# A change to a kernel

A Trainium2 kernel in raw Bass. Each change is traced through the code before it is run; then its result is given, and at the end why.

## The inputs

From the reference program:

~~~python
kernel_name = 'mk_vit_tower_d1_tok_img768_r4_f3a22c'
~~~

The reference program's inputs, by name, type and shape:

~~~text
x: float32 [8, 3, 96, 96]
L0_tok_w: float32 [192, 3, 8, 8]
L0_tok_b: float32 [192]
L0_attn_W_in: float32 [192, 902]
L0_attn_conv_w: float32 [512, 4]
L0_attn_conv_b: float32 [512]
L0_attn_dt_bias: float32 [6]
L0_attn_A_log: float32 [6]
L0_attn_D: float32 [6]
L0_attn_norm_w: float32 [384]
L0_attn_W_out: float32 [384, 192]
L0_ffn_ln1_w: float32 [192]
L0_ffn_ln1_b: float32 [192]
L0_ffn_ln2_w: float32 [192]
L0_ffn_ln2_b: float32 [192]
L0_ffn_attn_qkv_w: float32 [192, 576]
L0_ffn_attn_qkv_b: float32 [576]
L0_ffn_attn_proj_w: float32 [192, 192]
L0_ffn_attn_proj_b: float32 [192]
L0_ffn_w_g: float32 [192, 8]
L0_ffn_exp_fc_w: float32 [8, 192, 768]
L0_ffn_exp_fc_b: float32 [8, 1, 768]
L0_ffn_exp_proj_w: float32 [8, 768, 192]
L0_ffn_exp_proj_b: float32 [8, 1, 192]
~~~

## The kernel

This version passes the check below. Parts that the changes do not touch are left out, as marked.

~~~python
from contextlib import ExitStack
import concourse.bass as bass
from concourse import mybir
ALU = mybir.AluOpType
ACT = mybir.ActivationFunctionType
F32 = mybir.dt.float32
BF16 = mybir.dt.bfloat16
I32 = mybir.dt.int32
AX = mybir.AxisListType
IMAGES = 8
CHANNELS, SIDE, PATCH = 3, 96, 8
GRID = SIDE // PATCH
TOKENS = GRID * GRID
T = TOKENS // 2
TILES = 2 * IMAGES
D = 192
HALF = D // 2
NTOK = IMAGES * TOKENS
D_INNER = 2 * D
HEADS, HEAD = 6, 64
STATE = 64
NCH = (D_INNER + 2 * STATE) // 128
TAPS = 4
D_PROJ = 2 * D_INNER + 2 * STATE + HEADS
AHEADS, AHEAD = 12, 16
PAD = 32
GROUPS = AHEADS // 4
EXPERTS = 8
CAP = 360
CHUNK = CAP // 3
FF = 4 * D
FT = FF // 128
ROW = D + EXPERTS + 1
GATE0, TOKCOL = D, D + EXPERTS
SLOTS = EXPERTS * CAP
OUT_OF_RANGE = 8192.0
EPS = 1e-5
QMAX = 127.0
MAGIC = 12582912.0
assert CAP == int(2 * 1.25 * NTOK // EXPERTS) and CAP % 2 == 0 and NTOK == TILES * T
def tower(nc, a, out):
    with ExitStack() as ctx:
        def sb(name, shape, dt=F32):
            return ctx.enter_context(nc.sbuf_tensor(name, shape, dt))
        def over(arena, at, shape, dt=F32):
            names = "abcdef"[:len(shape) - 1]
            size = 1
            for n in shape[1:]:
                size *= n
            end = at + (size if dt == F32 else size // 2)
            view = arena[0:shape[0], at:end]
            if dt != F32:
                view = view.bitcast(dt)
            return view.rearrange(f"p ({' '.join(names)}) -> p {' '.join(names)}", **dict(zip(names, shape[1:]))), end
        def sem(name):
            return ctx.enter_context(nc.semaphore(name))
        xslots = nc.dram_tensor("xslots", [SLOTS, ROW], F32, kind="Internal").ap()
        ysum = nc.dram_tensor("ysum", [NTOK + CAP, D], F32, kind="Internal").ap()
        ps = ctx.enter_context(nc.psum_tensor("ps", [128, 8, 512], F32))
# ... lines 60 to 62 left out
        probs, n = over(arena_p, 0, [T, GROUPS, 4, 3, T])
        probsT, _ = over(arena_p, n, [T, GROUPS, 4, 3, T])
# ... lines 65 to 77 left out
        xd, _ = over(arena_q, 0, [T, TILES, ROW])
        ident = sb("ident", [128, 128])
        identb = sb("identb", [128, 128], BF16)
        r_le_t = sb("r_le_t", [T, T], BF16)
        r_gt_s = sb("r_gt_s", [T, T], BF16)
        r_lt_t = sb("r_lt_t", [T, T], BF16)
        onesb = sb("onesb", [T, T], BF16)
        onecol = sb("onecol", [128, 1])
        sumrow = sb("sumrow", [128, 128])
        causal = sb("causal", [T, 3, T])
        maskneg = sb("maskneg", [T, 3, T], BF16)
        minus_half = sb("minus_half", [T, TILES])
        revw = sb("revw", [T, TILES, EXPERTS])
        restart = sb("restart", [T, EXPERTS * 2 * TILES])
        win = sb("win", [HALF, 2, D_PROJ])
# ... lines 93 to 106 left out
        vb = sb("vb", [T, D])
# ... lines 108 to 152 left out
        cbm = sb("cbm", [T, 3, T])
        yg = sb("yg", [128, 3, TOKENS])
        ysq = sb("ysq", [128, 3, TOKENS])
        msq = sb("msq", [T, 2])
        rms = sb("rms", [T, 2])
        xh = sb("xh", [T, 2, 2, D])
        xT = sb("xT", [HALF, 2, TOKENS])
        qs = sb("qs", [128, GROUPS, TOKENS])
        ks = sb("ks", [128, GROUPS, TOKENS])
        vaug = sb("vaug", [T, 2, AHEADS, PAD])
        smax = sb("smax", [T, 3, 4, 2])
        rden = sb("rden", [128, GROUPS, TOKENS])
        pvs = yg
        att = ysq
        x1 = sb("x1", [T, 2, D])
        xh2 = sb("xh2", [T, 2, D])
        x2 = sb("x2", [T, 2, D])
        x2T = sb("x2T", [HALF, 2, TOKENS])
        base = sb("base", [T, 2, D])
        lg = sb("lg", [T, TILES, EXPERTS])
        top = sb("top", [T, 2, TILES])
# ... lines 174 to 180 left out
        before = sb("before", [T, EXPERTS, 2 * TILES])
# ... lines 182 to 193 left out
        fill = sb("fill", [CHUNK, 3, ROW])
# ... lines 195 to 261 left out
        s_xT = sem("s_xT")
        s_q1 = sem("s_q1")
        s_k1 = sem("s_k1")
        s_q2 = sem("s_q2")
        s_k2 = sem("s_k2")
        s_v = sem("s_v")
        s_vaug = sem("s_vaug")
        s_s = sem("s_s")
        s_sub = sem("s_sub")
        s_exp = sem("s_exp")
        s_pT = sem("s_pT")
        s_pTe = sem("s_pTe")
        s_pv = sem("s_pv")
        s_ao = sem("s_ao")
        s_pvs = sem("s_pvs")
        s_sel = sem("s_sel")
        s_pr = sem("s_pr")
        s_x1 = sem("s_x1")
        s_base = sem("s_base")
        s_based = sem("s_based")
        s_var2 = sem("s_var2")
        s_rstd2 = sem("s_rstd2")
# ... lines 284 to 287 left out
        s_lgp = sem("s_lgp")
        s_lg = sem("s_lg")
        s_ln_step = sem("s_ln_step")
        s_max_step = sem("s_max_step")
        s_x1_step = sem("s_x1_step")
        s_ao_step = sem("s_ao_step")
        s_hot = sem("s_hot")
        s_pre = sem("s_pre")
        s_slot = sem("s_slot")
        s_pd = sem("s_pd")
        s_pe = sem("s_pe")
        s_gate = sem("s_gate")
        s_r_step = sem("s_r_step")
# ... lines 301 to 317 left out
        s_ex = [sem("s_ex0"), sem("s_ex1")]
        def bc(ap, n):
            return ap.unsqueeze(len(ap.shape)).to_broadcast(list(ap.shape) + [n])
        def bc_at(ap, at, n):
            v = ap.unsqueeze(at)
            s = list(v.shape)
            s[at] = n
            return v.to_broadcast(s)
        def imgs(t, i):
            return t[:, bass.ds(i * 2, 2), :]
        def tile(t, i, j):
            return t[:, bass.ds(i * 2 + j, 1), :].rearrange("t o d -> t (o d)")
        def run_slots(eng, slot):
            slot(0, 0, True, False)
            with eng.Fori(1, IMAGES - 2, 2) as i:
                slot(i, 1, False, False)
                slot(i + 1, 0, False, False)
            slot(7, 1, False, True)
        class Chain:
            def __init__(self, eng, s, i, per):
                self.eng, self.s, self.i, self.per, self.n = eng, s, i, per, 0
            def __call__(self, ins):
                self.n += 1
                ins.then_inc(self.s, 1)
                self.eng.wait_ge(self.s, self.i * self.per + self.n)
            def close(self):
                assert self.n == self.per, (self.n, self.per)
        block = ctx.enter_context(nc.Block())
        NPAR, NPART = 6, 14
        @block.sync
        def _(sp):
            def load(dst, src, s):
                sp.dma_start(dst, src).then_inc(s, 16)
# ... lines 351 to 372 left out
            def load_weights(e, p):
                load(fcw[:, p, :, :], a["L0_ffn_exp_fc_w"][e].rearrange("(c p) f -> p c f", p=HALF), s_ew[p])
                load(pjw[:, p, :, :], a["L0_ffn_exp_proj_w"][e].rearrange("(f p) d -> p f d", p=128), s_ew[p])
# ... lines 376 to 386 left out
            def load_rows(e, p):
                load(xs[:, p, :, :], xslots[bass.ds(e * CAP, CAP), :].rearrange("(c p) n -> p c n", p=CHUNK), s_ex[p])
# ... lines 389 to 404 left out
        def _(act):
            def load(dst, src, s):
                act.dma_start(dst, src).then_inc(s, 16)
            act_f = nc.scalar.activation
            for c in range(2):
                load(xin[:, c, NTOK // 2:], a["patches"][c * HALF:(c + 1) * HALF, NTOK // 2:], s_x)
            load(win_tok[:], a["patch_w"].rearrange("(c p) d -> p c d", p=HALF), s_w)
            for dst, name in ((tokb, "L0_tok_b"), (dtb, "L0_attn_dt_bias"), (alog, "L0_attn_A_log"),
                              (ln2w, "L0_ffn_ln2_w"), (ln2b, "L0_ffn_ln2_b"), (projb, "L0_ffn_attn_proj_b")):
                load(dst[:], a[name].rearrange("(o d) -> o d", o=1).to_broadcast(list(dst.shape)), s_w)
            act.wait_ge(s_w, 16 * 7)
            act_f(aexp[:], alog[:], ACT.Exp).then_inc(s_aexp, 1)
            act.wait_ge(s_rnd, 1)
            act_f(wqT[:].rearrange("p c k -> p (c k)"), rndw[:], ACT.Copy, bias=-MAGIC)
            act_f(xqT[:].rearrange("p c t -> p (c t)"), rnd, ACT.Copy, bias=-MAGIC).then_inc(s_q, 1)
            for b in range(IMAGES):
                act.wait_ge(s_hnT, b + 1)
                act_f(hnT[:, :, b * TOKENS:(b + 1) * TOKENS],
                      ps[0:HALF, b % 2, 0:2 * TOKENS].rearrange("k (c t) -> k c t", c=2), ACT.Copy).then_inc(s_hnTe, 1)
            act.wait_ge(s_dtT, 1)
            act_f(dtT[:].rearrange("h (n t) -> h n t", n=3), ps[0:HEADS, 2:5, 0:NTOK // 3], ACT.Copy).then_inc(s_dtTe, 1)
            act.wait_ge(s_dabs, 1)
            act_f(dexp[:], dabs[:], ACT.Exp, scale=-1.0).then_inc(s_dexp, 1)
            act.wait_ge(s_donep, 1)
            act_f(dlog[:], donep[:], ACT.Ln).then_inc(s_dlog, 1)
            def square(m):
                act.wait_ge(s_yg, m + 1)
                act_f(ysq[:], yg[:], ACT.Square).then_inc(s_ysq, 1)
            def ssm_slot(i, p, first, last):
                act.wait_ge(s_proj, i * 3 + 2)
                act.wait_ge(s_conv, i)
                act_f(xpad[:, 0:3, TAPS - 1:], ps[:, 1, 0:3 * TOKENS].rearrange("k (c t) -> k c t", c=3), ACT.Copy)
                act_f(xpad[:, 3, TAPS - 1:], ps[:, 2, 0:TOKENS], ACT.Copy).then_inc(s_xpad, 1)
                act.wait_ge(s_seg, i + 1)
                act.wait_ge(s_mix, i)
                act_f(decay[:].rearrange("s k h t -> s k (h t)"), ps[0:T, 5:8, 0:HEADS * T], ACT.Exp).then_inc(s_decay, 1)
                if not first:
                    square(i - 1)
                act.wait_ge(s_proj, i * 3 + 3)
                act_f(sz[:, p, :, :].rearrange("k c t -> k (c t)"), ps[:, 0, 0:3 * TOKENS], ACT.Silu).then_inc(s_z, 1)
                act.wait_ge(s_conv, i + 1)
                act_f(xc[:, p, :, :], conv[:], ACT.Silu).then_inc(s_xc, 1)
            run_slots(act, ssm_slot)
            square(IMAGES - 1)
            act.wait_ge(s_part, 16 * NPART)
            def enter_T(m):
                act.wait_ge(s_xhT, m + 1)
                for c in range(2):
                    ins = act_f(xT[:, c, :], ps[0:HALF, 4, c * TOKENS:(c + 1) * TOKENS], ACT.Identity,
                                bias=ln1b[:, c:c + 1], scale=ln1w[:, c:c + 1])
                ins.then_inc(s_xT, 1)
            def weighted(m):
                act.wait_ge(s_pv, m + 1)
                act_f(pvs[:].rearrange("p c t -> p (c t)"), ps[:, 7, 0:GROUPS * TOKENS], ACT.Copy).then_inc(s_pvs, 1)
            def att_x2(m):
                act.wait_ge(s_x2T, m + 1)
                act_f(x2T[:], ps[0:HALF, 4, 0:2 * TOKENS].rearrange("k (c t) -> k c t", c=2), ACT.Copy).then_inc(s_x2Te, 1)
            def logits(m):
                act.wait_ge(s_lgp, m + 1)
                act_f(imgs(lg, m), ps[0:T, 4, 0:2 * EXPERTS].rearrange("t (j e) -> t j e", j=2), ACT.Copy).then_inc(s_lg, 1)
            def att_slot(i, p, first, last):
                if not first:
                    weighted(i - 1)
                act.wait_ge(s_q1, i + 1)
                for c in range(GROUPS):
                    ins = act_f(qs[:, c, :], ps[:, 5, c * TOKENS:(c + 1) * TOKENS], ACT.Identity, bias=qkb[:, 0, c:c + 1])
                ins.then_inc(s_q2, 1)
                for r in range(3):
                    act.wait_ge(s_sub, i * 3 + (r + 1))
                    act_f(probs[:, r], probs[:, r], ACT.Exp).then_inc(s_exp, 1)
                    act.wait_ge(s_pT, i * 3 + (r + 1))
                    act_f(probsT[:, r].rearrange("s (b g) k t -> s b (g k t)", b=2),
                          ps[0:T, 5:7, 0:6 * T], ACT.Copy).then_inc(s_pTe, 1)
                    if r == 1 and not last:
                        enter_T(i + 1)
                if not first:
                    att_x2(i - 1)
                    logits(i - 1)
            enter_T(0)
            run_slots(act, att_slot)
            weighted(IMAGES - 1)
            att_x2(IMAGES - 1)
            logits(IMAGES - 1)
            act.wait_ge(s_pd, 1)
            act_f(pexp[:], pdiff[:], ACT.Exp).then_inc(s_pe, 1)
            def exp_slot(e, p, first, last):
                for f in range(FT):
                    if f == 0:
                        act.wait_ge(s_pj, e)
                    act.wait_ge(s_fc, e * FT + (f + 1))
                    act_f(hid[:, f, :], ps[:, 2 + (2 * p + f) % 4, 0:CAP], ACT.Gelu,
                          bias=fcb[:, bass.ds(e * FT + f, 1)]).then_inc(s_gelu, 1)
            run_slots(act, exp_slot)
        @block.gpsimd
        def _(pool):
# ... lines 500 to 507 left out
            g.memset(restart[:], 1.0)
            g.memset(fill[:], 0.0)
            g.memset(onesb[:], 1.0)
            g.memset(onecol[:], 1.0)
            g.memset(minus_half[:], -0.5)
            g.memset(xpad[:, :, 0:TAPS - 1], 0.0)
            g.memset(vaug[:], 1.0)
            g.memset(wqk[:], 0.0)
            g.memset(projw[:], 0.0)
            g.memset(sumrow[:], 0.0)
            g.memset(qkb[:], 0.0).then_inc(s_padb, 1)
            pool.wait_ge(s_padb, 1)
            for m in (ident, identb):
                g.affine_select(out=m[:], in_=m[:], compare_op=ALU.not_equal, fill=1.0, base=0,
                                pattern=[[-1, 128]], channel_multiplier=1)
            g.affine_select(out=sumrow[:], in_=sumrow[:], compare_op=ALU.not_equal, fill=1.0, base=-AHEAD,
                            pattern=[[-PAD, 4], [0, PAD]], channel_multiplier=1)
            g.affine_select(out=r_le_t[:], in_=r_le_t[:], compare_op=ALU.is_ge, fill=0.0, base=0,
                            pattern=[[1, T]], channel_multiplier=-1)
            g.affine_select(out=r_gt_s[:], in_=r_gt_s[:], compare_op=ALU.is_gt, fill=0.0, base=0,
                            pattern=[[-1, T]], channel_multiplier=1)
            g.affine_select(out=r_lt_t[:], in_=r_lt_t[:], compare_op=ALU.is_gt, fill=0.0, base=0,
                            pattern=[[1, T]], channel_multiplier=-1)
            g.affine_select(out=causal[:, 0:3:2, :], in_=causal[:, 0:3:2, :], compare_op=ALU.is_ge, fill=0.0,
                            base=0, pattern=[[0, 2], [1, T]], channel_multiplier=-1)
            g.affine_select(out=maskneg[:, 0:3:2, :], in_=maskneg[:, 0:3:2, :], compare_op=ALU.is_ge, fill=-1e30,
                            base=0, pattern=[[0, 2], [-1, T]], channel_multiplier=1)
# ... lines 535 to 553 left out
            for k in range(2):
                for c in range(2):
                    src = wqkv[:, c, k * D:(k + 1) * D].rearrange("p (h d) -> p h d", d=AHEAD)
                    g.tensor_scalar(wqk[:, c, k, :, 0:AHEAD], src, 1.0 if k else scale, None, ALU.mult)
            g.tensor_scalar(qkb[:, 0, :], qkb[:, 0, :], scale, None, ALU.mult).then_inc(s_prep, 1)
            def pow_rms(m):
                pool.wait_ge(s_msq, m + 1)
                g.tensor_tensor(rms[:], msq[:], minus_half[:, 0:2], ALU.pow).then_inc(s_rms, 1)
            pool.wait_ge(s_as, 1)
            def ssm_slot(i, p, first, last):
                pool.wait_ge(s_seg, i)
                for k in range(3):
                    ins = g.tensor_tensor(amask[:, k], bc_at(bc_at(r_le_t[:], 1, HEADS), 1, 2),
                                          bc(asplit[:, k, bass.ds(i * 2, 2), :], T), ALU.mult)
                ins.then_inc(s_amask, 1)
                if not first:
                    pow_rms(i - 1)
            run_slots(pool, ssm_slot)
            pow_rms(IMAGES - 1)
            def rstd_ln(i):
                for n in range(2):
                    pool.wait_ge(s_var1, i * 2 + (n + 1))
                    g.tensor_tensor(rstd[:], veps[:], minus_half[:, 0:2], ALU.pow).then_inc(s_rstd1, 1)
            def after_attention(m):
                pool.wait_ge(s_x1, m + 1)
                pool.wait_ge(s_based, (m + 1) * 16)
                g.tensor_tensor(base[:], x1[:], imgs(h, m), ALU.add).then_inc(s_base, 1)
                pool.wait_ge(s_var2, m + 1)
                g.tensor_tensor(rstd[:], veps[:], minus_half[:, 0:2], ALU.pow).then_inc(s_rstd2, 1)
                pool.wait_ge(s_x2, m + 1)
                g.tensor_copy(xd[:, bass.ds(m * 2, 2), 0:D], x2[:]).then_inc(s_xd, 1)
            rstd_ln(0)
            g.iota(xd[:, :, TOKCOL].bitcast(I32), pattern=[[T, TILES]], base=0, channel_multiplier=1).then_inc(s_tokcol, 1)
            def att_slot(i, p, first, last):
                if not last:
                    rstd_ln(i + 1)
                if not first:
                    after_attention(i - 1)
# ... lines 592 to 603 left out
            pool.wait_ge(s_based, 16 * (IMAGES + 1))
            def exp_slot(e, p, first, last):
                pool.wait_ge(s_relay, e)
                pool.wait_ge(s_og, e + 1)
                pool.wait_ge(s_add, e * 48)
                g.tensor_tensor(sparep[:], onecol[0:1, :], onecol[0:1, :], ALU.mult).then_inc(s_relay, 1)
                for c in range(3):
                    g.indirect_dma_start(out=ysum[:, :],
                                         out_offset=bass.IndirectOffsetOnAxis(
                                             ap=xs[:, p, c, TOKCOL:TOKCOL + 1].bitcast(I32), axis=0),
                                         in_=og[:, p, c, :], in_offset=None, compute_op=ALU.add).then_inc(s_add, 16)
            run_slots(pool, exp_slot)
        @block.vector
        def _(dve):
            v = nc.vector
            dve.wait_ge(s_x, 16 * 4)
            v.tensor_reduce(absmax[0:HALF, 0:1], xin.rearrange("x c t -> x (c t)"), AX.X, ALU.max,
                            apply_absolute_value=True).then_inc(s_absmax, 1)
            dve.wait_ge(s_w, 16 * 7)
            v.tensor_reduce(absmax[0:HALF, 1:2], win_tok[:].rearrange("p j k -> p (j k)"), AX.X, ALU.max,
                            apply_absolute_value=True).then_inc(s_absmax, 1)
            dve.wait_ge(s_absall, 1)
            link = Chain(dve, s_a0, 0, 99)
# ... lines 627 to 653 left out
            for j in range(TILES):
                v.tensor_scalar(hn[:, j, :], h[:, j, :], mv_all[:, j, 0:1], rstd_all[:, j:j + 1],
                                ALU.subtract, ALU.mult).then_inc(s_hn, 1)
            dve.wait_ge(s_dtp, 1)
            link(v.tensor_tensor(dpre[:], ps[0:T, 5, 0:TILES * HEADS].rearrange("t (j h) -> t j h", h=HEADS),
# ... lines 659 to 680 left out
            def gate_y(m, q):
                step = Chain(dve, s_y_step, m, 1)
                dve.wait_ge(s_y, m + 1)
                for c in range(3):
                    ins = v.scalar_tensor_tensor(out=yg[:, c, :], in0=xc[:, q, c, :], scalar=dskip[:, c:c + 1],
                                                 in1=ps[:, 3, c * TOKENS:(c + 1) * TOKENS], op0=ALU.mult, op1=ALU.add)
                step(ins)
                v.tensor_tensor(yg[:], yg[:], sz[:, q], ALU.mult).then_inc(s_yg, 1)
            def residual(m):
                dve.wait_ge(s_wo, m + 1)
                v.tensor_scalar(msq[:], ps[0:T, 4, 400:402], 1.0 / D_INNER, EPS, ALU.mult, ALU.add).then_inc(s_msq, 1)
                dve.wait_ge(s_rms, m + 1)
                for j in range(2):
                    ins = v.scalar_tensor_tensor(out=tile(h, m, j), in0=ps[0:T, 4, j * D:(j + 1) * D],
                                                 scalar=rms[:, j:j + 1], in1=tile(h, m, j), op0=ALU.mult, op1=ALU.add)
                ins.then_inc(s_h1, 1)
            def ssm_slot(i, p, first, last):
                step = Chain(dve, s_conv_step, i, TAPS - 1)
                dve.wait_ge(s_xpad, i + 1)
# ... lines 700 to 725 left out
                dve.wait_ge(s_decay, i + 1)
                v.tensor_tensor(mix[:, p], decay[:], bc_at(cbm[:], 2, HEADS), ALU.mult).then_inc(s_mix, 1)
            run_slots(dve, ssm_slot)
            gate_y(IMAGES - 1, 1)
            residual(IMAGES - 1)
            def spread(step, src, s_var_):
                v.memset(spare[:], 0.0)
                v.bn_stats(stats[:, 0, :], src(0))
                step(v.bn_stats(stats[:, 1, :], src(1)))
                v.memset(spare[:], 0.0)
                v.bn_aggr(mv[:, 0, :], stats[:, 0, :])
                step(v.bn_aggr(mv[:, 1, :], stats[:, 1, :]))
                v.tensor_scalar_add(veps[:], mv[:, :, 1], EPS).then_inc(s_var_, 1)
            def normalise(src, dst, s_rstd_, count):
                dve.wait_ge(s_rstd_, count)
                for j in range(2):
                    ins = v.tensor_scalar(dst(j), src(j), mv[:, j, 0:1], rstd[:, j:j + 1], ALU.subtract, ALU.mult)
                return ins
            def enter(i, p):
                step = Chain(dve, s_ln_step, i, 5)
                spread(step, lambda j: tile(h, i, j), s_var1)
                step(normalise(lambda j: tile(h, i, j), lambda j: tile(u, i, j), s_rstd1, i * 2 + 1))
                spread(step, lambda j: tile(u, i, j), s_var1)
                normalise(lambda j: tile(u, i, j), lambda j: xh[:, p, j, :], s_rstd1, i * 2 + 2).then_inc(s_xh, 1)
                step.close()
            def softmax_shift(step, i, r):
                dve.wait_ge(s_s, i * 3 + (r + 1))
                if r < 2:
                    sc = ps[0:T, 2 * r:2 * r + 2, 0:6 * T].rearrange("t b (c s) -> t b c s", c=2)
                    own, both = sc[:, :, :, 0:T], sc[:, :, :, T:3 * T]
                    top4 = smax[:, r].rearrange("t (b c) j -> t b c j", b=2)
                    to = probs[:, r].rearrange("t (b c) k s -> t b c (k s)", b=2)
                else:
                    own, both, top4 = ps[0:T, 0:4, 0:T], ps[0:T, 0:4, T:3 * T], smax[:, r]
                    to = probs[:, r].rearrange("t g k s -> t g (k s)")
                v.tensor_reduce(top4[..., 0], own, AX.X, ALU.max)
                step(v.tensor_reduce(top4[..., 1], both, AX.X, ALU.max))
                v.tensor_tensor(to[..., 0:T], own, bc(top4[..., 0], T), ALU.subtract)
                v.tensor_tensor(to[..., T:3 * T], both, bc(top4[..., 1], 2 * T), ALU.subtract).then_inc(s_sub, 1)
            def attended(m):
                step = Chain(dve, s_ao_step, m, 1)
                dve.wait_ge(s_sel, m + 1)
                step(v.reciprocal(rden[:].rearrange("p c t -> p (c t)"), ps[:, 4, 0:GROUPS * TOKENS]))
                v.tensor_tensor(att[:], pvs[:], rden[:], ALU.mult).then_inc(s_ao, 1)
            def after_attention(m, between=None):
                step = Chain(dve, s_x1_step, m, 5)
                dve.wait_ge(s_pr, m + 1)
                step(v.tensor_tensor(x1[:], ps[0:T, 4, 0:2 * D].rearrange("t (j d) -> t j d", j=2),
                                     bc_at(projb[:], 1, 2), ALU.add))
                v.tensor_tensor(x1[:], x1[:], imgs(u, m), ALU.add).then_inc(s_x1, 1)
                dve.wait_ge(s_x1, m + 1)
                spread(step, lambda j: x1[:, j, :], s_var2)
                if between:
                    between()
                step(normalise(lambda j: x1[:, j, :], lambda j: xh2[:, j, :], s_rstd2, m + 1))
                step(v.tensor_tensor(xh2[:], xh2[:], bc_at(ln2w[:], 1, 2), ALU.mult))
                v.tensor_tensor(x2[:], xh2[:], bc_at(ln2b[:], 1, 2), ALU.add).then_inc(s_x2, 1)
                step.close()
            def att_slot(i, p, first, last):
                if not last:
                    enter(i + 1, 1 - p)
                dve.wait_ge(s_k1, i + 1)
                v.tensor_tensor(ks[:], ps[:, 6, 0:GROUPS * TOKENS].rearrange("p (c t) -> p c t", c=GROUPS),
                                bc(qkb[:, 1, :], TOKENS), ALU.add).then_inc(s_k2, 1)
                dve.wait_ge(s_v, i + 1)
                v.tensor_tensor(vaug[:, :, :, 0:AHEAD],
                                ps[0:T, 7, 0:2 * D].rearrange("t (j h d) -> t j h d", j=2, d=AHEAD),
                                bc_at(vb[:], 1, 2).rearrange("t j (h d) -> t j h d", d=AHEAD), ALU.add).then_inc(s_vaug, 1)
                if not first:
                    attended(i - 1)
                step = Chain(dve, s_max_step, i, 3)
                softmax_shift(step, i, 0)
                softmax_shift(step, i, 1)
                if first:
                    softmax_shift(step, i, 2)
                else:
                    after_attention(i - 1, lambda: softmax_shift(step, i, 2))
                step.close()
            dve.wait_ge(s_prep, 1)
            dve.wait_ge(s_part, 16 * NPART)
            dve.wait_ge(s_h1, IMAGES)
            enter(0, 0)
            run_slots(dve, att_slot)
            attended(IMAGES - 1)
            after_attention(IMAGES - 1)
            link = Chain(dve, s_r_step, 0, 99)
            dve.wait_ge(s_lg, IMAGES)
            src = lg
            for k in range(2):
# ... lines 815 to 819 left out
                if k == 0:
                    link(v.scalar_tensor_tensor(out=lg2[:], in0=hotb[:, 0], scalar=-3e38, in1=lg[:],
                                                op0=ALU.mult, op1=ALU.add))
                    src = lg2
            v.tensor_tensor(pdiff[:], top[:, 1, :], top[:, 0, :], ALU.subtract).then_inc(s_pd, 1)
            dve.wait_ge(s_pre, 1)
            prev = ps[0:T, 0, 0:2 * TILES * EXPERTS].rearrange("t (n e) -> t e n", e=EXPERTS)
# ... lines 827 to 846 left out
            link(v.tensor_tensor(g2[:], hotb[:, 1], bc(p2[:], EXPERTS), ALU.mult))
            v.tensor_tensor(xd[:, :, GATE0:GATE0 + EXPERTS], g1[:], g2[:], ALU.add).then_inc(s_gate, 1)
            def rows_out(e, p):
                dve.wait_ge(s_et, e + 1)
                for c in range(2):
                    ins = v.tensor_copy(xsT[:, p, c, :], ps[0:HALF, c, 0:CAP])
                ins.then_inc(s_ete, 1)
            rows_out(0, 0)
            dve.wait_ge(s_moeb, 16)
            def exp_slot(e, p, first, last):
                if not last:
                    rows_out(e + 1, 1 - p)
# ... lines 859 to 861 left out
                v.tensor_tensor(ob[:, 0:2, :], ps[0:CHUNK, 6, 0:2 * D].rearrange("s (c d) -> s c d", c=2),
                                bc_at(bias, 1, 2), ALU.add)
                v.tensor_tensor(ob[:, 2, :], ps[0:CHUNK, 7, 0:D], bias, ALU.add).then_inc(s_ob, 1)
                dve.wait_ge(s_ob, e + 1)
                dve.wait_ge(s_relay, e)
# ... lines 867 to 871 left out
        def _(pe):
# ... lines 873 to 906 left out
            def scan_out(m, q):
# ... lines 908 to 924 left out
                ins.then_inc(s_wo, 1)
            def ssm_slot(i, p, first, last):
                pe.wait_ge(s_dtx, i)
                pe.wait_ge(s_cbm, i)
                def project(bank, n, c0):
                    for c in range(n):
                        w = (c0 + c) * 128
                        for k in range(2):
                            ins = mm(ps[:, bank, c * TOKENS:(c + 1) * TOKENS], win[:, k, w:w + 128],
                                     hnT[:, k, bass.ds(i * TOKENS, TOKENS)], start=k == 0, stop=k == 1)
                    ins.then_inc(s_proj, 1)
# ... lines 936 to 958 left out
                pe.wait_ge(s_cT, (i + 1) * 16)
                mm(ps[0:T, 2, TOKENS:2 * TOKENS], xc[0:STATE, p, 3, 0:T], cT[:, :], start=True, stop=True)
                mm(ps[0:T, 2, 2 * TOKENS:2 * TOKENS + T], xc[0:STATE, p, 3, T:TOKENS], cT[:, T:TOKENS],
                   start=True, stop=True).then_inc(s_cb, 1)
            run_slots(pe, ssm_slot)
            scan_out(IMAGES - 1, 1)
            pe.wait_ge(s_prep, 1)
            pe.wait_ge(s_part, 16 * NPART)
            pe.wait_ge(s_h1, IMAGES)
            def weight_sums(m):
                pe.wait_ge(s_pvs, m + 1)
                mm(ps[:, 4, 0:GROUPS * TOKENS], sumrow[:], pvs[:].rearrange("p c t -> p (c t)"), start=True, stop=True
                   ).then_inc(s_sel, 1)
            def att_project(m):
                pe.wait_ge(s_ao, m + 1)
                for j in range(2):
                    for c in range(GROUPS):
                        ins = mm(ps[0:T, 4, j * D:(j + 1) * D], att[:, c, j * T:(j + 1) * T], projw[:, c, :],
                                 start=c == 0, stop=c == GROUPS - 1)
                ins.then_inc(s_pr, 1)
            def enter_T(m, p):
                pe.wait_ge(s_xh, m + 1)
                for c in range(2):
                    for j in range(2):
                        at = c * TOKENS + j * T
                        ins = tr(ps[0:HALF, 4, at:at + T], xh[:, p, j, c * HALF:(c + 1) * HALF], ident[0:T, 0:T])
                ins.then_inc(s_xhT, 1)
            def router_T(m):
                pe.wait_ge(s_x2, m + 1)
                for c in range(2):
                    for j in range(2):
                        at = c * TOKENS + j * T
                        ins = tr(ps[0:HALF, 4, at:at + T], x2[:, j, c * HALF:(c + 1) * HALF], ident[0:T, 0:T])
                ins.then_inc(s_x2T, 1)
            def router(m):
                pe.wait_ge(s_x2Te, m + 1)
                for j in range(2):
                    for c in range(2):
                        ins = mm(ps[0:T, 4, j * EXPERTS:(j + 1) * EXPERTS], x2T[:, c, j * T:(j + 1) * T], wg[:, c, :],
                                 start=c == 0, stop=c == 1)
                ins.then_inc(s_lgp, 1)
            rounds = [[(2 * r + n // 2, n % 2) for n in range(4)] for r in range(2)] + [[(n, 2) for n in range(4)]]
            def att_slot(i, p, first, last):
# ... lines 1002 to 1004 left out
                for k in range(2):
                    for c in range(GROUPS):
                        for f in range(2):
                            w = wqk[:, f, k, 4 * c:4 * c + 4, :].rearrange("p h d -> p (h d)")
                            ins = mm(ps[:, 5 + k, c * TOKENS:(c + 1) * TOKENS], w, xT[:, f, :], start=f == 0, stop=f == 1)
                    ins.then_inc(s_k1 if k else s_q1, 1)
                if not first:
                    pe.wait_ge(s_pvs, i)
                for j in range(2):
                    for f in range(2):
                        ins = mm(ps[0:T, 7, j * D:(j + 1) * D], xT[:, f, j * T:(j + 1) * T], wqkv[:, f, 2 * D:3 * D],
                                 start=f == 0, stop=f == 1)
                ins.then_inc(s_v, 1)
                if not first:
                    weight_sums(i - 1)
                def scores(r):
                    heads = 2 if r < 2 else 1
                    for bank in sorted({g for g, c in rounds[r]}):
                        mm(ps[0:T, bank, 0:heads * 3 * T].rearrange("t (c s) -> t c s", c=heads), identb[0:T, 0:T],
                           bc_at(maskneg[:].rearrange("t k s -> t (k s)"), 1, heads), start=True, stop=False)
                    for g, c in rounds[r]:
                        quad = slice(PAD * g, PAD * g + PAD)
                        at = c * 3 * T if r < 2 else 0
                        mm(ps[0:T, g, at:at + T], qs[quad, c, 0:T], ks[quad, c, 0:T], start=False, stop=False)
                        ins = mm(ps[0:T, g, at + T:at + 3 * T], qs[quad, c, T:TOKENS], ks[quad, c, :],
                                 start=False, stop=heads == 1 or c == 1)
                    ins.then_inc(s_s, 1)
                def turn(r):
                    pe.wait_ge(s_exp, i * 3 + (r + 1))
                    if r:
                        pe.wait_ge(s_pTe, i * 3 + r)
                    for n in range(4):
                        for k in range(3):
                            at = ((n % 2) * 3 + k) * T
                            ins = tr(ps[0:T, 5 + n // 2, at:at + T], probs[:, r, n, k, :], ident[0:T, 0:T])
                    ins.then_inc(s_pT, 1)
                def weigh(r):
                    pe.wait_ge(s_pTe, i * 3 + (r + 1))
                    for g, c in sorted(rounds[r], key=lambda head: head[1]):
                        n = rounds[r].index((g, c))
                        quad = slice(PAD * g, PAD * g + PAD)
                        at = c * TOKENS
                        mm(ps[quad, 7, at:at + TOKENS], vaug[:, 0, 4 * c + g, :],
                           probsT[:, r, n, 0:2, :].rearrange("s k t -> s (k t)"), start=True, stop=False)
                        ins = mm(ps[quad, 7, at + T:at + TOKENS], vaug[:, 1, 4 * c + g, :], probsT[:, r, n, 2, :],
                                 start=False, stop=True)
                    if r == 2:
                        ins.then_inc(s_pv, 1)
                pe.wait_ge(s_q2, i + 1)
                pe.wait_ge(s_k2, i + 1)
                scores(0)
                scores(1)
                if not first:
                    att_project(i - 1)
                turn(0)
                pe.wait_ge(s_sub, i * 3 + 2)
                scores(2)
                pe.wait_ge(s_vaug, i + 1)
                weigh(0)
                turn(1)
                if not first:
                    pe.wait_ge(s_x1, i)
                if not last:
                    enter_T(i + 1, 1 - p)
                weigh(1)
                turn(2)
                if not last:
                    pe.wait_ge(s_xT, i + 2)
                if not first:
                    router_T(i - 1)
                weigh(2)
                if not first:
                    router(i - 1)
            enter_T(0, 0)
            run_slots(pe, att_slot)
            weight_sums(IMAGES - 1)
            att_project(IMAGES - 1)
            pe.wait_ge(s_x1, IMAGES)
            router_T(IMAGES - 1)
            router(IMAGES - 1)
            pe.wait_ge(s_pd, 1)
            hot = hotb[:].rearrange("t k j e -> t (k j e)")
            mm(ps[0:T, 0, 0:2 * TILES * EXPERTS], r_lt_t[:], hot, start=True, stop=True)
            mm(ps[0:T, 1, 0:2 * TILES * EXPERTS], onesb[:], hot, start=True, stop=True).then_inc(s_pre, 1)
            def rows_in(e, p, n):
                pe.wait_ge(s_ex[p], n * 16)
                for c in range(2):
                    for k in range(3):
                        ins = tr(ps[0:HALF, c, k * CHUNK:(k + 1) * CHUNK], xs[:, p, k, c * HALF:(c + 1) * HALF],
                                 ident[0:CHUNK, 0:CHUNK])
                ins.then_inc(s_et, 1)
            pe.wait_ge(s_slot, 1)
            rows_in(0, 0, 1)
            def exp_slot(e, p, first, last):
                half = 1 if first else 4 if last else None
                n = half if half else (e + (1 if p else 2)) // 2
# ... lines 1101 to 1133 left out
_INS = ["x", "L0_tok_w", "L0_tok_b", "L0_attn_W_in", "L0_attn_conv_w", "L0_attn_conv_b", "L0_attn_dt_bias",
# ... lines 1135 to 1138 left out
_OUTS = [((IMAGES, TOKENS, D), "float32")]
def kernel(**inputs):
# ... lines 1141 to 1146 left out
    for name, x in _layouts({n: inputs[n] for n in _INS}).items():
        x = _np.ascontiguousarray(x)
        arrays[f"in_{name}_dram"] = x
        aps[name] = nc.dram_tensor(f"in_{name}_dram", x.shape, _mybir.dt.from_np(x.dtype), kind="ExternalInput").ap()
    shape, dtype = _OUTS[0]
    out = nc.dram_tensor("out_0_dram", shape, _mybir.dt.from_np(_np.dtype(dtype)), kind="ExternalOutput").ap()
# ... lines 1153 to 1156 left out
~~~

## The check

Each version is built for the chip and then run in the instruction-level simulator with its race detector on. The run must end, and the outputs must be finite and agree with the reference within bounds. A version can fail by a data race, a semaphore race, a deadlock, NaN or inf, wrong values, a read of memory that it has not written, or a refusal by the build. The simulator fills memory that was never written with NaN and refuses most reads of bytes that still belong to an earlier tile. The race detector takes semaphore waits and drains, with what follows from them, as order. Queue order serves between TensorE's matmuls and transposes, except in the row-tile case below; on another engine it does not order a compute instruction's write after an earlier compute instruction's read, whatever the distance. It also counts as data races, when nothing orders them, two engines on one PSUM bank and 32-partition quadrant, reads included; two matmuls from different row tiles of one tiling mode into one bank and quadrant; and two Pool instructions in which different Q7 cores both read or both write the same 16 partitions, the cores being counted from each operand's start partition. A wait on an engine's compute instruction covers its earlier compute instructions. Most reads of SBUF or PSUM bytes last written under another tensor's name are refused, padding included.

## Change 1, to the kernel above

~~~diff
--- before.py
+++ after.py
@@ -83,7 +83,6 @@
         r_lt_t = sb("r_lt_t", [T, T], BF16)
         onesb = sb("onesb", [T, T], BF16)
         onecol = sb("onecol", [128, 1])
-        sumrow = sb("sumrow", [128, 128])
         causal = sb("causal", [T, 3, T])
         maskneg = sb("maskneg", [T, 3, T], BF16)
         minus_half = sb("minus_half", [T, TILES])
@@ -159,10 +158,12 @@
         xT = sb("xT", [HALF, 2, TOKENS])
         qs = sb("qs", [128, GROUPS, TOKENS])
         ks = sb("ks", [128, GROUPS, TOKENS])
-        vaug = sb("vaug", [T, 2, AHEADS, PAD])
+        vpad = sb("vpad", [T, 2, AHEADS, PAD])
         smax = sb("smax", [T, 3, 4, 2])
-        rden = sb("rden", [128, GROUPS, TOKENS])
-        pvs = yg
+        sneg = sb("sneg", [T, 3, 4, 2])
+        psums = sb("psums", [T, 3, 4, 2])
+        rden = sb("rden", [T, 3, 4, 2])
+        rdenb = yg
         att = ysq
         x1 = sb("x1", [T, 2, D])
         xh2 = sb("xh2", [T, 2, D])
@@ -265,16 +266,18 @@
         s_q2 = sem("s_q2")
         s_k2 = sem("s_k2")
         s_v = sem("s_v")
-        s_vaug = sem("s_vaug")
+        s_vpad = sem("s_vpad")
         s_s = sem("s_s")
-        s_sub = sem("s_sub")
+        s_max = sem("s_max")
         s_exp = sem("s_exp")
         s_pT = sem("s_pT")
         s_pTe = sem("s_pTe")
         s_pv = sem("s_pv")
         s_ao = sem("s_ao")
-        s_pvs = sem("s_pvs")
-        s_sel = sem("s_sel")
+        s_psum = sem("s_psum")
+        s_rden = sem("s_rden")
+        s_rdenp = sem("s_rdenp")
+        s_rdenb = sem("s_rdenb")
         s_pr = sem("s_pr")
         s_x1 = sem("s_x1")
         s_base = sem("s_base")
@@ -291,6 +294,7 @@
         s_max_step = sem("s_max_step")
         s_x1_step = sem("s_x1_step")
         s_ao_step = sem("s_ao_step")
+        s_rden_step = sem("s_rden_step")
         s_hot = sem("s_hot")
         s_pre = sem("s_pre")
         s_slot = sem("s_slot")
@@ -453,9 +457,9 @@
                     ins = act_f(xT[:, c, :], ps[0:HALF, 4, c * TOKENS:(c + 1) * TOKENS], ACT.Identity,
                                 bias=ln1b[:, c:c + 1], scale=ln1w[:, c:c + 1])
                 ins.then_inc(s_xT, 1)
-            def weighted(m):
-                act.wait_ge(s_pv, m + 1)
-                act_f(pvs[:].rearrange("p c t -> p (c t)"), ps[:, 7, 0:GROUPS * TOKENS], ACT.Copy).then_inc(s_pvs, 1)
+            def spread_inverses(m):
+                act.wait_ge(s_rdenp, m + 1)
+                act_f(rdenb[:].rearrange("p c t -> p (c t)"), ps[:, 0, 0:GROUPS * TOKENS], ACT.Copy).then_inc(s_rdenb, 1)
             def att_x2(m):
                 act.wait_ge(s_x2T, m + 1)
                 act_f(x2T[:], ps[0:HALF, 4, 0:2 * TOKENS].rearrange("k (c t) -> k c t", c=2), ACT.Copy).then_inc(s_x2Te, 1)
@@ -463,26 +467,36 @@
                 act.wait_ge(s_lgp, m + 1)
                 act_f(imgs(lg, m), ps[0:T, 4, 0:2 * EXPERTS].rearrange("t (j e) -> t j e", j=2), ACT.Copy).then_inc(s_lg, 1)
             def att_slot(i, p, first, last):
-                if not first:
-                    weighted(i - 1)
                 act.wait_ge(s_q1, i + 1)
                 for c in range(GROUPS):
                     ins = act_f(qs[:, c, :], ps[:, 5, c * TOKENS:(c + 1) * TOKENS], ACT.Identity, bias=qkb[:, 0, c:c + 1])
                 ins.then_inc(s_q2, 1)
-                for r in range(3):
-                    act.wait_ge(s_sub, i * 3 + (r + 1))
-                    act_f(probs[:, r], probs[:, r], ACT.Exp).then_inc(s_exp, 1)
+                def weights(r):
+                    act.wait_ge(s_max, i * 3 + (r + 1))
+                    for n in range(4):
+                        bank, at = (2 * r + n // 2, n % 2 * 3 * T) if r < 2 else (n, 0)
+                        act_f(probs[:, r, n, 0, :], ps[0:T, bank, at:at + T], ACT.Exp, bias=sneg[:, r, n, 0:1])
+                        ins = act_f(probs[:, r, n, 1:3, :].rearrange("t k s -> t (k s)"),
+                                    ps[0:T, bank, at + T:at + 3 * T], ACT.Exp, bias=sneg[:, r, n, 1:2])
+                    ins.then_inc(s_exp, 1)
+                def turned(r):
                     act.wait_ge(s_pT, i * 3 + (r + 1))
                     act_f(probsT[:, r].rearrange("s (b g) k t -> s b (g k t)", b=2),
                           ps[0:T, 5:7, 0:6 * T], ACT.Copy).then_inc(s_pTe, 1)
-                    if r == 1 and not last:
-                        enter_T(i + 1)
+                weights(0)
+                weights(1)
+                turned(0)
+                if not last:
+                    enter_T(i + 1)
+                turned(1)
+                weights(2)
+                turned(2)
+                spread_inverses(i)
                 if not first:
                     att_x2(i - 1)
                     logits(i - 1)
             enter_T(0)
             run_slots(act, att_slot)
-            weighted(IMAGES - 1)
             att_x2(IMAGES - 1)
             logits(IMAGES - 1)
             act.wait_ge(s_pd, 1)
@@ -511,17 +525,14 @@
             g.memset(onecol[:], 1.0)
             g.memset(minus_half[:], -0.5)
             g.memset(xpad[:, :, 0:TAPS - 1], 0.0)
-            g.memset(vaug[:], 1.0)
+            g.memset(vpad[:], 0.0)
             g.memset(wqk[:], 0.0)
             g.memset(projw[:], 0.0)
-            g.memset(sumrow[:], 0.0)
             g.memset(qkb[:], 0.0).then_inc(s_padb, 1)
             pool.wait_ge(s_padb, 1)
             for m in (ident, identb):
                 g.affine_select(out=m[:], in_=m[:], compare_op=ALU.not_equal, fill=1.0, base=0,
                                 pattern=[[-1, 128]], channel_multiplier=1)
-            g.affine_select(out=sumrow[:], in_=sumrow[:], compare_op=ALU.not_equal, fill=1.0, base=-AHEAD,
-                            pattern=[[-PAD, 4], [0, PAD]], channel_multiplier=1)
             g.affine_select(out=r_le_t[:], in_=r_le_t[:], compare_op=ALU.is_ge, fill=0.0, base=0,
                             pattern=[[1, T]], channel_multiplier=-1)
             g.affine_select(out=r_gt_s[:], in_=r_gt_s[:], compare_op=ALU.is_gt, fill=0.0, base=0,
@@ -748,25 +759,32 @@
                 spread(step, lambda j: tile(u, i, j), s_var1)
                 normalise(lambda j: tile(u, i, j), lambda j: xh[:, p, j, :], s_rstd1, i * 2 + 2).then_inc(s_xh, 1)
                 step.close()
-            def softmax_shift(step, i, r):
+            def maxima(i, r):
+                step = Chain(dve, s_max_step, i * 3 + r, 1)
                 dve.wait_ge(s_s, i * 3 + (r + 1))
                 if r < 2:
                     sc = ps[0:T, 2 * r:2 * r + 2, 0:6 * T].rearrange("t b (c s) -> t b c s", c=2)
                     own, both = sc[:, :, :, 0:T], sc[:, :, :, T:3 * T]
                     top4 = smax[:, r].rearrange("t (b c) j -> t b c j", b=2)
-                    to = probs[:, r].rearrange("t (b c) k s -> t b c (k s)", b=2)
                 else:
                     own, both, top4 = ps[0:T, 0:4, 0:T], ps[0:T, 0:4, T:3 * T], smax[:, r]
-                    to = probs[:, r].rearrange("t g k s -> t g (k s)")
                 v.tensor_reduce(top4[..., 0], own, AX.X, ALU.max)
                 step(v.tensor_reduce(top4[..., 1], both, AX.X, ALU.max))
-                v.tensor_tensor(to[..., 0:T], own, bc(top4[..., 0], T), ALU.subtract)
-                v.tensor_tensor(to[..., T:3 * T], both, bc(top4[..., 1], 2 * T), ALU.subtract).then_inc(s_sub, 1)
+                v.tensor_scalar(sneg[:, r], smax[:, r], -1.0, None, ALU.mult).then_inc(s_max, 1)
+            def weight_sums(i, r):
+                dve.wait_ge(s_exp, i * 3 + (r + 1))
+                v.tensor_reduce(psums[:, r, :, 0], probs[:, r, :, 0, :], AX.X, ALU.add)
+                return v.tensor_reduce(psums[:, r, :, 1], probs[:, r, :, 1:3, :].rearrange("t g k s -> t g (k s)"),
+                                       AX.X, ALU.add)
+            def inverses(i):
+                step = Chain(dve, s_rden_step, i, 1)
+                step(weight_sums(i, 2))
+                v.reciprocal(rden[:], psums[:]).then_inc(s_rden, 1)
             def attended(m):
-                step = Chain(dve, s_ao_step, m, 1)
-                dve.wait_ge(s_sel, m + 1)
-                step(v.reciprocal(rden[:].rearrange("p c t -> p (c t)"), ps[:, 4, 0:GROUPS * TOKENS]))
-                v.tensor_tensor(att[:], pvs[:], rden[:], ALU.mult).then_inc(s_ao, 1)
+                dve.wait_ge(s_pv, m + 1)
+                dve.wait_ge(s_rdenb, m + 1)
+                v.tensor_tensor(att[:].rearrange("p c t -> p (c t)"), ps[:, 7, 0:GROUPS * TOKENS],
+                                rdenb[:].rearrange("p c t -> p (c t)"), ALU.mult).then_inc(s_ao, 1)
             def after_attention(m, between=None):
                 step = Chain(dve, s_x1_step, m, 5)
                 dve.wait_ge(s_pr, m + 1)
@@ -784,23 +802,26 @@
             def att_slot(i, p, first, last):
                 if not last:
                     enter(i + 1, 1 - p)
+                if not first:
+                    attended(i - 1)
                 dve.wait_ge(s_k1, i + 1)
                 v.tensor_tensor(ks[:], ps[:, 6, 0:GROUPS * TOKENS].rearrange("p (c t) -> p c t", c=GROUPS),
                                 bc(qkb[:, 1, :], TOKENS), ALU.add).then_inc(s_k2, 1)
                 dve.wait_ge(s_v, i + 1)
-                v.tensor_tensor(vaug[:, :, :, 0:AHEAD],
+                v.tensor_tensor(vpad[:, :, :, 0:AHEAD],
                                 ps[0:T, 7, 0:2 * D].rearrange("t (j h d) -> t j h d", j=2, d=AHEAD),
-                                bc_at(vb[:], 1, 2).rearrange("t j (h d) -> t j h d", d=AHEAD), ALU.add).then_inc(s_vaug, 1)
-                if not first:
-                    attended(i - 1)
-                step = Chain(dve, s_max_step, i, 3)
-                softmax_shift(step, i, 0)
-                softmax_shift(step, i, 1)
+                                bc_at(vb[:], 1, 2).rearrange("t j (h d) -> t j h d", d=AHEAD), ALU.add).then_inc(s_vpad, 1)
+                maxima(i, 0)
+                maxima(i, 1)
+                def third():
+                    weight_sums(i, 0)
+                    weight_sums(i, 1)
+                    maxima(i, 2)
                 if first:
-                    softmax_shift(step, i, 2)
+                    third()
                 else:
-                    after_attention(i - 1, lambda: softmax_shift(step, i, 2))
-                step.close()
+                    after_attention(i - 1, third)
+                inverses(i)
             dve.wait_ge(s_prep, 1)
             dve.wait_ge(s_part, 16 * NPART)
             dve.wait_ge(s_h1, IMAGES)
@@ -965,10 +986,6 @@
             pe.wait_ge(s_prep, 1)
             pe.wait_ge(s_part, 16 * NPART)
             pe.wait_ge(s_h1, IMAGES)
-            def weight_sums(m):
-                pe.wait_ge(s_pvs, m + 1)
-                mm(ps[:, 4, 0:GROUPS * TOKENS], sumrow[:], pvs[:].rearrange("p c t -> p (c t)"), start=True, stop=True
-                   ).then_inc(s_sel, 1)
             def att_project(m):
                 pe.wait_ge(s_ao, m + 1)
                 for j in range(2):
@@ -1009,14 +1026,12 @@
                             ins = mm(ps[:, 5 + k, c * TOKENS:(c + 1) * TOKENS], w, xT[:, f, :], start=f == 0, stop=f == 1)
                     ins.then_inc(s_k1 if k else s_q1, 1)
                 if not first:
-                    pe.wait_ge(s_pvs, i)
+                    pe.wait_ge(s_ao, i)
                 for j in range(2):
                     for f in range(2):
                         ins = mm(ps[0:T, 7, j * D:(j + 1) * D], xT[:, f, j * T:(j + 1) * T], wqkv[:, f, 2 * D:3 * D],
                                  start=f == 0, stop=f == 1)
                 ins.then_inc(s_v, 1)
-                if not first:
-                    weight_sums(i - 1)
                 def scores(r):
                     heads = 2 if r < 2 else 1
                     for bank in sorted({g for g, c in rounds[r]}):
@@ -1044,9 +1059,9 @@
                         n = rounds[r].index((g, c))
                         quad = slice(PAD * g, PAD * g + PAD)
                         at = c * TOKENS
-                        mm(ps[quad, 7, at:at + TOKENS], vaug[:, 0, 4 * c + g, :],
+                        mm(ps[quad, 7, at:at + TOKENS], vpad[:, 0, 4 * c + g, :],
                            probsT[:, r, n, 0:2, :].rearrange("s k t -> s (k t)"), start=True, stop=False)
-                        ins = mm(ps[quad, 7, at + T:at + TOKENS], vaug[:, 1, 4 * c + g, :], probsT[:, r, n, 2, :],
+                        ins = mm(ps[quad, 7, at + T:at + TOKENS], vpad[:, 1, 4 * c + g, :], probsT[:, r, n, 2, :],
                                  start=False, stop=True)
                     if r == 2:
                         ins.then_inc(s_pv, 1)
@@ -1057,27 +1072,36 @@
                 if not first:
                     att_project(i - 1)
                 turn(0)
-                pe.wait_ge(s_sub, i * 3 + 2)
-                scores(2)
-                pe.wait_ge(s_vaug, i + 1)
-                weigh(0)
-                turn(1)
                 if not first:
                     pe.wait_ge(s_x1, i)
                 if not last:
                     enter_T(i + 1, 1 - p)
+                pe.wait_ge(s_exp, i * 3 + 2)
+                scores(2)
+                pe.wait_ge(s_vpad, i + 1)
+                weigh(0)
+                turn(1)
+                if not last:
+                    pe.wait_ge(s_xT, i + 2)
+                if not first:
+                    router_T(i - 1)
                 weigh(1)
                 turn(2)
-                if not last:
-                    pe.wait_ge(s_xT, i + 2)
-                if not first:
-                    router_T(i - 1)
+                if not first:
+                    router(i - 1)
+                pe.wait_ge(s_rden, i + 1)
+                for c in range(GROUPS):
+                    for j in range(2):
+                        at = c * TOKENS + j * T
+                        for g in range(4):
+                            r, n = (g // 2, g % 2 * 2 + c) if c < 2 else (2, g)
+                            ins = mm(ps[PAD * g:PAD * g + PAD, 0, at:at + T],
+                                     rden[:, r, n, j:j + 1].to_broadcast([T, PAD]), ident[0:T, 0:T],
+                                     start=True, stop=True)
+                ins.then_inc(s_rdenp, 1)
                 weigh(2)
-                if not first:
-                    router(i - 1)
             enter_T(0, 0)
             run_slots(pe, att_slot)
-            weight_sums(IMAGES - 1)
             att_project(IMAGES - 1)
             pe.wait_ge(s_x1, IMAGES)
             router_T(IMAGES - 1)
~~~

### Trace

1. The diff in order.
 - SBUF: drops `sumrow`; `vaug` becomes `vpad`; adds `sneg` and `psums`; shrinks `rden` to [T,3,4,2]; `rdenb = yg` replaces `pvs = yg`.
 - Semaphores: `s_vpad`, `s_max`, `s_psum`, `s_rden`, `s_rdenp`, `s_rdenb` and `s_rden_step` arrive; `s_vaug`, `s_sub`, `s_pvs` and `s_sel` leave.
 - ScalarE: `weighted` becomes `spread_inverses` (bank 0 to `rdenb`); Exp reads score banks 0 to 3 with bias `sneg`; the slot is reordered.
 - Pool: `vpad` is zeroed, the `sumrow` fill is gone.
 - VectorE: `maxima`, `weight_sums`, `inverses`; `attended` reads bank 7 and `rdenb`, before `ks` is made.
 - TensorE: the sum matmul is gone, V waits on `s_ao`, the transposes and `router` move, and 24 small matmuls put inverses in bank 0.

2. Space. Per partition `sumrow` returns 512 bytes and the old `rden` 3*144*4 = 1728. The three new [3,4,2] tensors take 96 bytes each. The total shrinks.

3. Operands. Each Exp takes a [72,1] bias pointer from `sneg`, which ScalarE accepts. `attended` has one PSUM input and one SBUF input. The new matmul has stationary [72,32] made from one broadcast column, moving `ident[0:T,0:T]`, and output on one quadrant by 72 columns of bank 0. Starts at partitions 0, 32, 64 and 96 are legal column tiles, and 432 fp32 columns fit one bank. The definition of `mm` is left out. Product: out[d,t] = rden[t], the wanted spread.

4. Are the score banks shared by two engines at once? `weights(0)` reads banks 0 and 1 after `s_max` 3i+1, while `maxima(i, 1)` reads banks 2 and 3. `scores(2)` rewrites 0 to 3 after `pe.wait_ge(s_exp, i * 3 + 2)`; that Exp itself waited on `s_max` 3i+2, which covers both maxima. Both readers are ordered before the rewrite. `weights(2)` starts after `s_max` 3i+3, when VectorE has finished with those banks.

5. Are the small statistics raced or stale? `step(...)` in `maxima` waits for the second reduction, covering the first, before `sneg` is formed. For slot 0 the `s_max_step` waits are 1, 2, 3; for slot 1 they are 4, 5, 6. In `inverses` the wait on `weight_sums(i, 2)` covers the sums of rounds 0 and 1. The next slot's overwrite of `psums` comes after `dve.wait_ge(s_rdenb, m + 1)`, which descends from `s_rden` through TensorE and ScalarE. `rden` is protected by the same wait, and `sneg` by the `s_exp` waits.

6. Banks 0 and 7 between slots. The bank 0 inverses follow `s_rden`, hence every Exp of the slot. The next `scores(0)` waits for `s_q2`, whose Activations come after `spread_inverses` on ScalarE, so the read is covered. Bank 7 is rewritten by V only after `pe.wait_ge(s_ao, i)`, after `attended(i - 1)` has read it. `attended` now stands before `s_k1` and needs only `s_pv` and `s_rdenb` of the previous slot, so it does not block itself.

7. Slot 0 on all queues. TensorE: scores 0 and 1, `turn(0)` (`s_exp` 1), `enter_T(1)`, `scores(2)` after `s_exp` 2, `weigh(0)` after `s_pTe` 1, `turn(1)`, wait `s_xT` 2, `weigh(1)` after `s_pTe` 2, `turn(2)` after `s_exp` 3, wait `s_rden` 1. ScalarE: `weights(0)`, `weights(1)`, `turned(0)`, `enter_T(1)` (gives `s_xT` 2), `turned(1)`, `weights(2)`, `turned(2)`. VectorE gives `s_max` 3 and, after `s_exp` 3, `s_rden` 1. TensorE then raises `s_rdenp` to 1 and ScalarE raises `s_rdenb` to 1. `first` skips `router`, `att_x2` and `logits`. Slot 0 ends.

8. Slot 1, i = 1, up to its middle. `attended(0)` finds `s_pv` 1 and `s_rdenb` 1 and gives `s_ao` 1; V and `att_project(0)` proceed. `after_attention(0, third)` publishes `s_x1` 1, then runs `third`, which needs `s_exp` 4 and 5 and `s_s` 6. `scores(2)` comes after `pe.wait_ge(s_x1, 1)` and `s_exp` 5, both attainable. `s_x2` reaches 1, so `router_T(0)` can run after `s_xT` 3 and raises `s_x2T` to 1. `weigh(1)` and `turn(2)` follow, with `s_exp` 6 given by `weights(2)`. Bank 4 changes hands under `s_x1`, then `s_xT`.

9. Does the end of slot 1 close on both queues? TensorE next meets `router(i - 1)`, i.e. `router(0)`, whose first line is `pe.wait_ge(s_x2Te, m + 1)`: `s_x2Te` must reach 1. Its only printed increment is in `att_x2`; for m = 0 that call is in ScalarE's slot 1. There the printed order is `turned(2)`, `spread_inverses(i)`, then `att_x2(i - 1)`. `spread_inverses(1)` waits for `s_rdenp` 2. The counter is 1 after slot 0, and the increment to 2 is `ins.then_inc(s_rdenp, 1)`, placed after `router(i - 1)` on TensorE.

10. Can anything break that circle? TensorE holds at `s_x2Te >= 1` with value 0; ScalarE holds at `s_rdenp >= 2` with value 1. Both waits stand on the engines' own instruction streams. The Trainium skill's TensorE page limits queue reordering to pulling LDWEIGHTS ahead of in-flight matmuls; matmuls stay in program order, so the inverse matmuls do not pass the wait. The left-out `att_slot` lines on TensorE are before the projections, while every line from `turn(2)` to the increment is printed, as is ScalarE's whole slot. VectorE can publish `s_rden` 2, but that helps neither side. It then stops in slot 2 at `attended(1)`, lacking `s_pv` 2.

11. Remaining places. `rdenb` is first written after `s_rdenp` 1, behind `scan_out` in TensorE order and behind `square(7)` through later waits; its bytes keep the name `yg`. `vpad` columns 16 to 31 are zero from Pool before `s_prep`. The unused `s_psum` is harmless.

12. Weighing. Steps 4 to 6 leave no unordered access ahead of the stop, and operands look legal. The circle of step 9 is met in slot 1 on every schedule, before any output. The forecast is a deadlock between TensorE at `router(0)` and ScalarE at `spread_inverses(1)`.

Verdict before the run: it deadlocks (chance of passing: 2 in 100).

### Result

The version deadlocked.

~~~text
DeadlockException: Deadlock detected!
simulate(): machine quiescent with 42 timeline(s) still parked — deadlock:
  core 0 I-1746: parked on SemWait { wait: SyncWait { sync_type: semaphore, id: 176, ant_name: Some("s_pv"), wait_mode: sem_ge_reg, wait_value: None, wait_reg: Some("DVE_tmp_1541") }, receive_overhead_ns: 11 }
  core 0 I-2807: parked on SemWait { wait: SyncWait { sync_type: semaphore, id: 191, ant_name: Some("s_x2Te"), wait_mode: sem_ge_reg, wait_value: None, wait_reg: Some("PE_PE_run_slots_fori_2656_i_snap_2659") }, receive_overhead_ns: 29 }
  core 0 I-3471: parked on SemWait { wait: SyncWait { sync_type: semaphore, id: 184, ant_name: Some("s_base"), wait_mode: sem_ge_reg, wait_value: None, wait_reg: Some("SP_tmp_113") }, receive_overhead_ns: 0 }
[cut]
~~~

## Trying a fix

Step 9 found this circle. The message's I-2807, parked on `s_x2Te`, is TensorE in `router(0)`; I-1746, on `s_pv` under a DVE register, matches step 10's `attended(1)`. I-3471 waits downstream on `s_base`. ScalarE's `s_rdenp` wait is not in the printed part; the message is cut.

~~~diff
--- before.py
+++ after.py
@@ -492,8 +492,8 @@
                 weights(2)
                 turned(2)
-                spread_inverses(i)
                 if not first:
                     att_x2(i - 1)
                     logits(i - 1)
+                spread_inverses(i)
             enter_T(0)
             run_slots(act, att_slot)
~~~

ScalarE now raises `s_x2Te` and drains `router(i - 1)` before awaiting `s_rdenp`, matching TensorE's order. `router_T` and `turn(2)` already precede both. No semaphore count or space total changes. The next `s_q2` still covers the bank 0 read, and `s_rdenb` now also covers `logits` reading bank 4. Remaining risk is a hidden fault in the broadcast stationary operand or the left-out lines; it seems modest. Chance of passing: 86 in 100.

The patched version passed the check.

The patched version passes, so the circle is gone in every slot and no second fault showed; it was not run on a chip. It is a cure: `spread_inverses(i)` moves behind `att_x2(i - 1)` and `logits(i - 1)`, no wait is added, and the order given up could never complete. No other printed place needs the swap. That I-3471 is downstream rests on left-out `sync` lines, so it is only likely.

## Why change 1 failed

The deciding rule comes from the code: no wait may stand, in its own stream, ahead of the increment that the other engine needs before it can answer. Before the change, ScalarE's slot met `att_x2(i - 1)` right after its loop over the three rounds. None of the waits ahead of it needed `router(i - 1)`: TensorE's `turn(2)` and `router_T(i - 1)` stood before that call. The Trainium skill's debugging page names unsatisfiable semaphore waits as a cause of hangs, so a chip would hang too; not run.

The trace in hindsight. The forecast of a deadlock was right. Step 9 decided it, and step 10 closed the ways out. The counter values in both hold. Step 11's order of the first `rdenb` write after the old uses of `yg` rests on `scan_out` lines that are left out, and step 3 rests on the unseen definition of `mm`. The patched version keeps both, so the check accepts them, without settling the chip. It also keeps the bank handovers of steps 4 and 6.

To carry over. When a new producer and consumer pair is inserted into two in-order engine streams that already exchange semaphores, list both streams side by side in each kind of slot (first, middle and last), and check that neither waits for an increment that the other can reach only after one standing behind that wait.
